# A change to a kernel

A Trainium2 kernel in raw Bass. Each change is traced through the code before it is run; then its result is given, and at the end why.

## The inputs

The reference program's inputs, by name, type and shape:

~~~text
x: float32 [2, 64, 1024]
ctx_4096: float32 [2, 1024, 1024]
L0_xattn_x1_scale: float32 [1]
L0_xattn_x1_zp: float32 [1]
L0_xattn_x2_scale: float32 [1]
L0_xattn_x2_zp: float32 [1]
L0_attn_wq: float32 [1024, 1024]
L0_attn_bq: float32 [1024]
L0_attn_wk: float32 [1024, 256]
L0_attn_bk: float32 [256]
L0_attn_wv: float32 [1024, 256]
L0_attn_bv: float32 [256]
L0_ffn_A: float32 [64, 16, 1024]
L0_ffn_B: float32 [64, 1024, 16]
L0_ffn_Wr: float32 [64, 1024]
L1_xattn_affine_w: float32 [16]
L1_xattn_affine_b: float32 [1]
L1_attn_Wq: float32 [1024, 1024]
L1_attn_Wk: float32 [1024, 256]
L1_attn_Wv: float32 [1024, 256]
L1_attn_Wo: float32 [1024, 1024]
L1_ffn_route_w: float32 [8, 1024]
L1_ffn_A: float32 [8, 16, 1024]
L1_ffn_Bw: float32 [8, 1024, 16]
~~~

## The kernel

This version passes the check below. Parts that the changes do not touch are left out, as marked.

~~~python
from contextlib import ExitStack
import numpy as np
import concourse.bass as bass
from concourse import mybir
F32 = mybir.dt.float32
BF16 = mybir.dt.bfloat16
U32 = mybir.dt.uint32
ALU = mybir.AluOpType
ACT = mybir.ActivationFunctionType
AX = mybir.AxisListType
P = 128
NB = 2
S = 64
D = 1024
KT = D // P
HALF = 512
H, KV, DH = 32, 8, 32
DKV = KV * DH
# ... lines 19 to 23 left out
LO, HI = 128, 8
EXPERTS, RANK = 64, 16
EXP1 = 8
SCALING0 = 2.0
QMAX = 255.0
QMID = 128.0
EPS = 1e-5
ATTN_SCALE = float(1.0 / np.sqrt(np.float32(DH)))
# ... lines 32 to 38 stand in the diff
MASKED = -1.0e30
NORM_OF = (0, 1, 2, 4, 5)
CHUNKS = tuple((i // 4, 2 * (i % 4), 2) for i in range(7)) + ((1, 6, 1), (1, 7, 1))
C_ID, C_COS, C_SIN, C_MASK, C_IOTA, C_PCOL, C_SELJ, C_SELK = 0, 128, 160, 192, 256, 264, 265, 273
C_ALL = 289
def shape_constants():
    c = np.zeros((P, C_ALL), np.float32)
    c[:, C_ID:C_ID + P] = np.eye(P, dtype=np.float32)
    half = DH // 2
    inv = (1.0 / np.float32(10000.0) ** (np.arange(half, dtype=np.float32) / np.float32(half))).astype(np.float32)
    pos = (np.arange(P) % S).astype(np.float32)
    ang = (pos[:, None] * inv[None, :]).astype(np.float32)
    c[:, C_COS:C_COS + DH] = np.tile(np.cos(ang), (1, 2))
    c[:, C_SIN:C_SIN + DH] = np.concatenate([-np.sin(ang), np.sin(ang)], axis=1)
    c[:, C_MASK:C_MASK + S] = np.where(np.arange(S)[None, :] <= pos[:, None], 0.0, MASKED)
    c[:, C_IOTA:C_IOTA + HI] = np.arange(HI)
    c[:, C_PCOL] = np.arange(P)
    f = np.arange(P) % S
# ... lines 57 to 61 left out
def build(nc, A, out):
    with ExitStack() as ctx:
        sems = {}
        def sem(name):
            if name not in sems:
                sems[name] = ctx.enter_context(nc.semaphore(name))
            return sems[name]
        def sb(name, shape, dt=F32):
            return ctx.enter_context(nc.sbuf_tensor(name, shape, dt))
        ring = sb("ring", [P, 4 * 2048])
        arc = sb("arc", [P, 8192])
        ard = sb("ard", [P, 8192])
        are = sb("are", [P, 12288])
        x = sb("x", [P, D])
        xn = sb("xn", [P, D])
        xnT = sb("xnT", [P, D])
        bufX = sb("bufX", [P, 2048])
        bufY = sb("bufY", [P, 2048])
        bufZ = sb("bufZ", [P, 1280])
        vsb = sb("vsb", [P, NB, DKV])
        hi_mask = sb("hi_mask", [P, TILES * NN, HI], U8)
        knn_d = sb("knn_d", [P, NPTS])
        knn_rows = sb("knn_rows", [P, KT * (EXP1 + P)])
        wrT = sb("wrT", [P, KT, EXPERTS])
        cst = sb("cst", [P, C_ALL])
        scal = sb("scal", [P, 24])
        sc2 = sb("sc2", [P, 16])
# ... lines 89 to 94 stand in the diff
        idx = sb("idx", [P, TILES, NN], U32)
        lo_part = sb("lo_part", [P, TILES * NN], U32)
        lof = sb("lof", [P, TILES * NN])
        hi_part = sb("hi_part", [P, TILES * NN], U32)
        loT = sb("loT", [P, len(GROUPS), P], BF16)
# ... lines 100 to 106 stand in the diff
        scale_row = bufY[0:1, 1536 + P:1540 + P]
        xout = bufX[:, 0:D]
        ident = cst[:, C_ID:C_ID + P]
        cosb = cst[:, C_COS:C_COS + DH]
        sinb = cst[:, C_SIN:C_SIN + DH]
        maskb = cst[:, C_MASK:C_MASK + S]
        iota8 = cst[:, C_IOTA:C_IOTA + HI]
        pcol = cst[:, C_PCOL:C_PCOL + 1]
        idle_pat = cst[:, C_ID:C_ID + P].bitcast(BF16)
        s1, z1, s2, z2 = (scal[:, i:i + 1] for i in range(4))
        r1, r2, d1, d2, ss = (sc2[:, i:i + 1] for i in range(5))
        banks = ctx.enter_context(nc.psum_tensor("banks", [P, 4 * NPTS], F32))
# ... lines 119 to 123 left out
        bank = [pair[i // 2][:, (i % 2) * HALF:(i % 2 + 1) * HALF] for i in range(8)]
        c2 = arc[:, :].bitcast(BF16).rearrange("p (b k n) -> p b k n", b=NB, k=KT)
        BT = arc[:, :].rearrange("p (c n) -> p c n", c=KT)
        Wo = arc[:, :].rearrange("p (k n) -> p k n", k=KT)
        AT = ard[:, :].rearrange("p (k n) -> p k n", k=KT)
# ... lines 129 to 173 left out
        def _(sp):
            def load(dst, src, name):
                sp.dma_start(dst, src).then_inc(sem(name), 16)
# ... lines 177 to 181 left out
            sp.wait_ge(sem("ld_cst"), 16)
# ... lines 183 to 190 left out
            sp.wait_ge(sem("ctx_quant"), 5)
# ... lines 192 to 195 left out
            for i in range(4):
                sp.wait_ge(sem("prep_filled"), 4 * i + 4)
                load(slot[i].rearrange("p (k n) -> p k n", k=16),
                     A["L0_ffn_B"].rearrange("k (p i) r -> p k (i r)", i=8)[:, 16 * i:16 * i + 16, :], f"ld_b{i}")
            sp.wait_ge(sem("qkv_done"), 1)
            load(Wkv1[:, :, 0:DKV], A["L1_attn_Wk"].rearrange("(k p) n -> p k n", p=P), "ld_wk")
            load(Wkv1[:, :, DKV:2 * DKV], A["L1_attn_Wv"].rearrange("(k p) n -> p k n", p=P), "ld_wv")
            sp.wait_ge(sem("stats_ready"), 3)
# ... lines 204 to 206 left out
            def low_rows(i):
                t0, t1 = GROUPS[i]
                b, r = t0 // 8, slice((t0 % 8) * NN, (t0 % 8) * NN + (t1 - t0) * NN)
                sp.wait_ge(sem("loT_ready"), i + 1)
                sp.dma_start(lo_scratch[b, r, :], loT[0:(t1 - t0) * NN, i, :]).then_inc(sem("flat_done"), 16)
                sp.wait_ge(sem("flat_done"), 16 * (i + 1))
                sp.wait_ge(sem("prep_filled"), 24 + 8 * b)
# ... lines 214 to 216 left out
                         lo_scratch[b, 32 * c:32 * c + 32, :].rearrange("p n -> (p n)").partition_broadcast(P), f"row_done{q}")
            low_rows(0)
            sp.wait_ge(sem("h0_filled"), 2)
# ... lines 220 to 226 stand in the diff
                sp.dma_start(out_v[:, h * HALF:(h + 1) * HALF], xout[:, h * HALF:(h + 1) * HALF]).then_inc(sem("stored"), 16)
            sp.wait_ge(sem("stored"), 32)
        @block.tensor
        def _(pe):
            mm, tp = nc.tensor.matmul, nc.tensor.transpose
            def dist(t):
# ... lines 233 to 241 left out
                for h in range(2):
                    m = mm(dist_buf(t)[:, h * HALF:(h + 1) * HALF], q, knn_R[b][:, h * HALF:(h + 1) * HALF],
                           start=True, stop=True)
                m.then_inc(sem("dist_ready"), 1)
            def hold_clock(n, bk, low=0):
                for _ in range(n):
                    mm(bank[bk][low:P, 0:2 * P], idle_pat[:, low:P], idle_pat[:, :], start=True, stop=True)
# ... lines 249 to 252 left out
            def transpose_x(n):
                for h in range(2):
                    pe.wait_ge(sem("xn_ready"), 2 * NORM_OF[n] + h + 1)
# ... lines 256 to 261 left out
                    pe.wait_ge(sem("perm_ready"), (g - 16) // 2 + 1)
# ... lines 263 to 273 left out
            def preps(first, n, banks, at=()):
                for i in range(n):
                    if i in at:
                        dist(at[i])
                    if i >= len(banks):
                        pe.wait_ge(sem("prep_evac"), first + i - len(banks) + 1)
                    prep(first + i, banks[i % len(banks)])
# ... lines 281 to 307 left out
            def transpose_low(i):
                t0, t1 = GROUPS[i]
                pe.wait_ge(sem("lo_ready"), i + 1)
                tp(bank[LOW_BANK[i]][0:(t1 - t0) * NN, 0:P], lof[:, t0 * NN:t1 * NN], ident).then_inc(sem("loT_filled"), 1)
            def second_attention():
# ... lines 313 to 340 left out
                def values(u):
                    a, rp = u // 2, u % 2
                    pe.wait_ge(sem("v_ready"), 8)
# ... lines 344 to 401 left out
                for h in range(2):
                    out_projection(h, range(4, KT))
            def attention(l, at, prep_a, prep_b):
# ... lines 405 to 411 stand in the diff
                    m.then_inc(sem("wrT_filled"), 1)
                    preps(*prep_a, {7: 9})
                    pe.wait_ge(sem("prep_evac"), prep_a[0] + prep_a[1])
# ... lines 415 to 418 left out
                def scores(r):
                    for a in range(2):
                        for j in range(4):
                            for b in range(NB):
                                m = mm(bank[2 + r][S * b:S * b + S, (4 * a + j) * S:(4 * a + j + 1) * S],
                                       qT[32 * r:32 * r + 32, 4 * a + j, S * b:S * b + S],
                                       kTt[32 * r:32 * r + 32, a, S * b:S * b + S], start=True, stop=True)
# ... lines 426 to 434 left out
                pe.wait_ge(sem("v_ready"), 4)
                preps(*prep_b)
                probs_transposed(0)
                pe.wait_ge(sem("prep_evac"), prep_b[0] + prep_b[1])
                pe.wait_ge(sem("v_ready"), 4 * (l + 1))
# ... lines 440 to 455 left out
            mm(bank[4][:, 0:4], onesr[:, :], scale_row, start=True, stop=True).then_inc(sem("scal_spread"), 1)
# ... lines 457 to 482 left out
            hold_clock(10, 2)
# ... lines 484 to 488 left out
            hold_clock(10, 2)
            pe.wait_ge(sem("stats_ready"), 2)
            add_bias(2)
            add_bias(3)
# ... lines 493 to 499 stand in the diff
            hold_clock(6, 4)
            transpose_x(2)
            pe.wait_ge(sem("xnT_ready"), 8)
            for k in range(KT):
                m = mm(bank[6][:, 0:EXPERTS], xnTk[:, k, :], wrT[:, k, :], start=(k == 0), stop=(k == KT - 1))
            m.then_inc(sem("route_filled"), 1)
            for h in range(2):
                for k in range(KT):
# ... lines 508 to 510 left out
                        dist(11)
                    if h and k == 6:
                        dist(12)
# ... lines 514 to 525 stand in the diff
            pe.wait_ge(sem("hgT_ready"), 2)
            for h in range(2):
                for c in range(KT):
# ... lines 529 to 534 left out
                    m = mm(expert_out(h, 6), xnTk[:, c, :], BT[:, c, :].rearrange("p (i q) -> p i q", i=8)[:, :, 64 * h:64 * h + 64],
                           start=(c == 0), stop=(c == KT - 1))
                m.then_inc(sem("ffn0_filled"), 1)
            hold_clock(16, 5)
# ... lines 539 to 548 stand in the diff
                    transpose_low(3)
                elif p == 2:
                    pe.wait_ge(sem("dist_free"), TILES)
                elif p == 3:
                    pe.wait_ge(sem("loT_ready"), 4)
                pe.wait_ge(sem(f"onehot_set{p}"), 1)
# ... lines 555 to 575 stand in the diff
                    m = tp(bank[2 + h][:, k * P:(k + 1) * P], a1raw[:, (4 * h + k) * P:(4 * h + k + 1) * P], ident)
                m.then_inc(sem("f1_filled"), 1)
            pe.wait_ge(sem("perm_ready"), 9)
            for h in range(2):
                for i in range(4):
                    m = tp(bank[6 + h][:, i * P:(i + 1) * P], permuted[8][:, (4 * h + i) * P:(4 * h + i + 1) * P], ident)
                m.then_inc(sem("f1_filled"), 1)
            for k in range(KT):
                m = tp(bank[0][:, k * EXP1:(k + 1) * EXP1], rwraw[:, k * P:(k + 1) * P], ident[0:EXP1, 0:EXP1])
            m.then_inc(sem("f1_filled"), 1)
            hold_clock(8, 1)
# ... lines 587 to 591 left out
            hold_clock(26, 2)
# ... lines 593 to 598 left out
            pe.wait_ge(sem("wh_ready"), 1)
            tp(bank[7][:, 0:P], xn[:, 0:P], ident).then_inc(sem("whT_filled"), 1)
# ... lines 601 to 605 left out
        def _(act):
            cp = nc.scalar.copy
# ... lines 608 to 613 left out
            def permute(u):
# ... lines 615 to 618 left out
                        act.wait_ge(sem("perm_ready"), 4)
# ... lines 620 to 622 left out
                cp(permuted[u].rearrange("p (i k r) -> p i k r", i=8, k=8), src).then_inc(sem("perm_ready"), 1)
            def evac_preps(first, n, banks):
                for i in range(n):
                    g, bk = first + i, banks[i % len(banks)]
                    act.wait_ge(sem("prep_filled"), g + 1)
                    s, j = (g // 4) % 4, g % 4
                    if g < 16:
                        dst = AT[:, 2 * j:2 * j + 2, 256 * s:256 * s + 256]
                        src = bank[bk][:, :].rearrange("p (k n) -> p k n", k=2)
                    else:
                        dst = BT[:, 2 * s + j // 2, (j % 2) * HALF:(j % 2 + 1) * HALF]
                        src = bank[bk][:, :]
                    cp(dst, src).then_inc(sem("prep_evac"), 1)
            def attention(l, prep_a, prep_b):
                if prep_a:
                    act.wait_ge(sem("wrT_filled"), 1)
                    cp(wrT[:, :, :].rearrange("p k e -> p (k e)"), bank[4][:, :]).then_inc(sem("wrT_ready"), 1)
                    evac_preps(*prep_a)
                def evac_v():
                    act.wait_ge(sem("qkv_done"), l + 1)
                    for b in range(NB):
                        for dup in range(2):
                            cp(vsb[S * dup:S * dup + S, b, :], bank[7][S * b:S * b + S, 0:DKV]).then_inc(sem("v_ready"), 1)
                for h in range(2):
                    act.wait_ge(sem("qT_filled"), 2 * l + h + 1)
                    cp(bufZ[:, h * HALF:(h + 1) * HALF], bank[2 + h][:, :]).then_inc(sem("qkT_ready"), 1)
                act.wait_ge(sem("kT_filled"), l + 1)
                cp(bufZ[:, D:D + 2 * P], bank[6][:, 0:2 * P]).then_inc(sem("qkT_ready"), 1)
                evac_v()
                def exponentials(r):
                    act.wait_ge(sem("scores_shifted"), 4 * l + r + 1)
                    p = bufY[:, r * HALF:(r + 1) * HALF]
                    nc.scalar.activation(p, p, ACT.Exp, scale=ATTN_SCALE).then_inc(sem("probs_ready"), 1)
                def evac_probs(r):
                    act.wait_ge(sem("PT_filled"), 4 * l + r + 1)
                    cp(bufX[:, r * HALF:(r + 1) * HALF], bank[2 + r][:, :]).then_inc(sem("PT_ready"), 1)
                permute(0)
                permute(1)
                exponentials(0)
                exponentials(1)
                evac_preps(*prep_b)
                exponentials(2)
                exponentials(3)
                for r in range(4):
                    evac_probs(r)
            def load(dst, src, name):
                act.dma_start(dst, src).then_inc(sem(name), 16)
# ... lines 670 to 686 left out
            nc.scalar.activation(quant_x, xn[:, :], ACT.Relu, bias=z1, scale=r1).then_inc(sem("x_quant"), 1)
# ... lines 688 to 690 left out
            for h in range(2):
                act.wait_ge(sem("xnT_filled"), h + 1)
                for b in range(NB):
                    src = bank[NORM_BANK[0] + h][:, :].rearrange("p (k m) -> p k m", k=4)[:, :, S * b:S * b + S]
                    cp(c1T[:, 4 * h:4 * h + 4, b, S * b:S * b + S], src).then_inc(sem("xnT_ready"), 1)
            for i in range(3, 6):
                scale_ctx(i)
            def column_sums(b):
                act.wait_ge(sem("xattn0_filled"), b + 1)
                o, s = S * b, S * (1 - b)
                for h in range(2):
                    nc.scalar.activation(bufX[o:o + S, h * HALF:(h + 1) * HALF], bank[4 + 2 * b + h][s:s + S, :],
                                         ACT.Copy, scale=sc2[s:s + S, 2:3]).then_inc(sem("colsum_ready"), 1)
# ... lines 704 to 709 left out
            def evac_stage(n):
                for h in range(2):
                    act.wait_ge(sem("xnT_filled"), 2 * n + h + 1)
                    cp(xnT[:, h * HALF:(h + 1) * HALF], bank[NORM_BANK[n] + h][:, :]).then_inc(sem("xnT_ready"), 1)
            evac_stage(1)
            for i, (o, n) in enumerate(((0, HALF), (HALF, HALF), (0, DKV))):
                act.wait_ge(sem("k_filled") if i == 2 else sem("q_filled"), 1 if i == 2 else i + 1)
# ... lines 717 to 723 stand in the diff
                n = (GROUPS[i][1] - GROUPS[i][0]) * NN
                act.wait_ge(sem("loT_filled"), i + 1)
                cp(loT[0:n, i, :], bank[LOW_BANK[i]][0:n, 0:P]).then_inc(sem("loT_ready"), 1)
            act.wait_ge(sem("route_top"), 1)
            nc.scalar.activation(rt[:, 256:320], rt[:, 0:64], ACT.Exp, bias=rstd[:, 2:3]).then_inc(sem("route_exp"), 1)
# ... lines 729 to 752 stand in the diff
                cp(w1T[:, 4 * h:4 * h + 4, EXP1:EXP1 + P], bank[2 + h][:, :].rearrange("p (k n) -> p k n", k=4))\
                    .then_inc(sem("f1_evac"), 1)
            for h in range(2):
                act.wait_ge(sem("f1_filled"), h + 3)
                cp(BT1[:, h * HALF:(h + 1) * HALF], bank[6 + h][:, :]).then_inc(sem("f1_evac"), 1)
            act.wait_ge(sem("f1_filled"), 5)
            cp(w1T[:, :, 0:EXP1], bank[0][:, 0:KT * EXP1].rearrange("p (k n) -> p k n", k=KT)).then_inc(sem("f1_evac"), 1)
            evac_stage(3)
            def queries(a):
                act.wait_ge(sem("qT_filled"), 3 + a)
                cp(bufZ[:, a * HALF:(a + 1) * HALF], bank[4 + a][:, :]).then_inc(sem("qkT_ready"), 1)
            def exponentials(u):
                act.wait_ge(sem("scores_shifted"), 4 + u + 1)
                p = bufY[:, u * HALF:(u + 1) * HALF]
                nc.scalar.activation(p, p, ACT.Exp, scale=ATTN_SCALE).then_inc(sem("probs_ready"), 1)
            def evac_probs(u):
                act.wait_ge(sem("PT_filled"), 4 + u + 1)
                cp(bufX[:, PT_AT[u] * HALF:(PT_AT[u] + 1) * HALF].rearrange("p (r m) -> p r m", r=2),
                   half_of(u)).then_inc(sem("PT_ready"), 1)
            def evac_heads(a):
                act.wait_ge(sem("oT_filled"), a + 1)
                cp(xnT[:, a * HALF:(a + 1) * HALF], bank[0 if a else 4][:, :]).then_inc(sem("oT_ready"), 1)
            act.wait_ge(sem("kT_filled"), 2)
# ... lines 776 to 784 stand in the diff
            evac_probs(1)
            queries(1)
            evac_heads(0)
# ... lines 788 to 794 left out
            cp(xnTk[:, 0, :], bank[7][:, 0:P]).then_inc(sem("whT_ready"), 1)
        @block.vector
        def _(dve):
            v = nc.vector
            chain = [0]
            def link(ins):
                chain[0] += 1
                ins.then_inc(sem("dve_chain"), 1)
# ... lines 803 to 808 stand in the diff
                    meanwhile()
                dve.wait_ge(sem("rstd_ready"), n + 1)
                for h in range(2):
                    c = slice(h * HALF, (h + 1) * HALF)
                    ins = v.tensor_scalar(xn[:, c], x[:, c], mv[:, 0:1], rstd[:, 0:1], ALU.subtract, ALU.mult)
                    ins.then_inc(sem("xn_ready" if n else "xn_normal"), 1)
                return ins
# ... lines 816 to 825 left out
            def second_max(t):
                dve.wait_ge(sem("dist_free"), t + 1)
                v.max(v8[:, 1, :], knn_d[:, :]).then_inc(sem("max_done"), 1)
            def second_index(t):
                dve.wait_ge(sem("max_done"), 2 * t + 2)
                v.max_index(idx[:, t, 8:16], v8[:, 1, :], knn_d[:, :]).then_inc(sem("tile_done"), 1)
# ... lines 832 to 837 left out
            def index_parts(i):
                t0, t1 = GROUPS[i]
                c = slice(t0 * NN, t1 * NN)
                ib = idx[:, t0:t1, :].rearrange("p t k -> p (t k)")
                dve.wait_ge(sem("tile_done"), t1)
                v.tensor_scalar(lo_part[:, c], ib, LO - 1, None, ALU.bitwise_and)
                link(v.tensor_scalar(hi_part[:, c], ib, 7, None, ALU.logical_shift_right))
                v.tensor_copy(lof[:, c], lo_part[:, c]).then_inc(sem("lo_ready"), 1)
                n = (t1 - t0) * NN
                v.tensor_tensor(hi_mask[:, c, :], hi_part[:, c].unsqueeze(2).to_broadcast([P, n, HI]),
                                iota8.unsqueeze(1).to_broadcast([P, n, HI]), ALU.is_equal).then_inc(sem("hi_mask_set"), 1)
            def onehot(q):
                b, c = q // 4, q % 4
                dve.wait_ge(sem(f"row_done{q}"), 16)
                a = LOb[b][:, 4096 * c:4096 * c + 4096]
                v.tensor_scalar(a, a, pcol, None, ALU.is_equal).then_inc(sem(f"onehot_set{q}"), 1)
            def rope(src, lo, g):
                hd, nr = DH // 2, src.shape[1] // (g * DH)
                ps = src.rearrange("p (r j d) -> p r j d", j=g, d=DH)
                flat, prod = bufX[:, lo:lo + nr * g * DH], bufZ[:, lo:lo + nr * g * DH]
                dst = flat.rearrange("p (j r d) -> p r j d", j=g, d=DH)
# ... lines 859 to 867 stand in the diff
                second_index(4)
                first_index(5)
                take_out(5)
                for t in range(5, 9):
                    advance(t)
                sdv = sden[:, :].rearrange("p (a r j) -> p r a j", a=2, r=4)
                for r in range(4):
                    dve.wait_ge(sem("scores_filled"), r + 1)
                    ps = bank[2 + r][:, :].rearrange("p (c m) -> p c m", c=8)
                    pd = bufY[:, r * HALF:(r + 1) * HALF].rearrange("p (c m) -> p c m", c=8)
                    mx = rt[:, 8 * r:8 * r + 8]
                    link(v.tensor_reduce(mx, ps, AX.X, ALU.max))
                    v.tensor_tensor(pd, ps, mx.unsqueeze(2).to_broadcast([P, 8, S]), ALU.subtract)\
                        .then_inc(sem("scores_shifted"), 1)
                second_max(9)
                for r in range(4):
                    dve.wait_ge(sem("probs_ready"), r + 1)
                    ins = v.tensor_reduce(sdv[:, r], bufY[:, r * HALF:(r + 1) * HALF].rearrange("p (a j m) -> p a j m", a=2, j=4),
                                          AX.X, ALU.add)
                link(ins)
                link(v.reciprocal(smx[:, :], sden[:, :]))
                first_max(10)
                for n in range(2):
                    dve.wait_ge(sem("attn_filled"), n + 1)
                    rd = smx[:, :].rearrange("p (a n g u) -> p n a g u", a=2, n=2, g=4)[:, n]
                    ov = xn[:, :].rearrange("p (a n g u d) -> p n a g u d", a=2, n=2, g=4, u=2)[:, n]
                    for u in range(2):
                        b = bank[(2 if n else 6) + u].rearrange("p (a n g d) -> p n a g d", a=2, n=2, g=4)[:, n]
                        for a in range(2):
                            ins = v.tensor_tensor(ov[:, a, :, u, :], b[:, a], rd[:, a, :, u].unsqueeze(2).to_broadcast([P, 4, DH]),
                                                  ALU.mult)
                    link(ins)
                    xs, xh = (t[:, :].rearrange("p (a n m) -> p n a m", a=2, n=2)[:, n] for t in (x, xn))
                    link(v.tensor_tensor(xs, xs, xh, ALU.add))
                    for a in range(2):
                        ins = v.bn_stats(stats[:, 2 * n + a, :], xs[:, a])
                link(ins)
            def features():
# ... lines 906 to 912 left out
                v.tensor_tensor(ptp[:, 2], left[:, :, :], ptp[:, 1], ALU.subtract).then_inc(sem("parts_ready"), 1)
# ... lines 914 to 919 left out
            def quantiser():
                dve.wait_ge(sem("scal_spread"), 1)
                link(v.tensor_copy(scal[:, 0:4], bank[4][:, 0:4]))
                v.reciprocal(sc2[:, 0:1], s1).then_inc(sem("scal_ready"), 1)
                v.reciprocal(sc2[:, 1:2], s2).then_inc(sem("scal_ready"), 1)
                v.tensor_scalar(sc2[:, 2:3], z1, -1.0, QMID, ALU.mult, ALU.add).then_inc(sem("scal_ready"), 1)
                v.tensor_scalar(sc2[:, 3:4], z2, -1.0, QMID, ALU.mult, ALU.add).then_inc(sem("scal_ready"), 1)
                v.tensor_tensor(sc2[:, 4:5], s1, s2, ALU.mult).then_inc(sem("scal_ready"), 1)
# ... lines 928 to 948 left out
            dve.wait_ge(sem("xn_ready"), 2)
# ... lines 950 to 955 left out
            for b in range(NB):
# ... lines 957 to 966 left out
                for h in range(2):
                    dve.wait_ge(sem("colsum_ready"), 2 * b + h + 1)
                    ins = v.scalar_tensor_tensor(out=bufX[o:o + S, D + h * HALF:D + (h + 1) * HALF],
                                                 in0=bank[4 + 2 * b + h][o:o + S, :], scalar=sc2[o:o + S, 7:8],
                                                 in1=bufX[o:o + S, h * HALF:(h + 1) * HALF], op0=ALU.add, op1=ALU.add)
                    if b:
                        link(ins)
                        xs = x[:, h * HALF:(h + 1) * HALF]
                        link(v.scalar_tensor_tensor(out=xs, in0=bufX[:, D + h * HALF:D + (h + 1) * HALF], scalar=ss,
                                                    in1=xs, op0=ALU.mult, op1=ALU.add))
                        ins = statistics(h)
                if b == 0:
                    ins.then_inc(sem("sum0_free"), 1)
            link(ins)
            normalise(1, lambda: second_max(3))
            first_max(4)
            second_index(3)
            first_index(4)
            take_out(4)
            second_max(4)
            dve.wait_ge(sem("ld_cst"), 16)
            dve.wait_ge(sem("ld_affine"), 32)
# ... lines 989 to 1003 stand in the diff
            link(v.max(v8[:, 3, :], s1_))
            link(v.match_replace(s2_, v8[:, 3, :], s1_, LOWEST))
            link(v.tensor_tensor(sel, s2_, s, ALU.not_equal))
            index_parts(0)
            dve.wait_ge(sem("route_exp"), 1)
# ... lines 1009 to 1015 stand in the diff
                dve.wait_ge(sem("h0_filled"), h + 1)
                if h == 0:
                    dve.wait_ge(sem("xnT_ready"), 8)
                v.tensor_tensor(xn[:, h * HALF:(h + 1) * HALF].rearrange("p (e r) -> p e r", r=RANK),
                                bank[4 + h][:, :].rearrange("p (e r) -> p e r", r=RANK),
                                G[:, 32 * h:32 * h + 32].unsqueeze(2).to_broadcast([P, 32, RANK]), ALU.mult)\
                    .then_inc(sem("hg_ready"), 1)
            gated(0)
            second_index(10)
            first_index(11)
            take_out(11)
            second_max(11)
            first_max(12)
            gated(1)
            second_index(11)
# ... lines 1031 to 1034 left out
            def mixed_experts(h):
                dve.wait_ge(sem("ffn0_filled"), h + 1)
                xv = x[:, h * HALF:(h + 1) * HALF]
                link(v.scalar_tensor_tensor(out=xv, in0=bank[6 + h][:, :], scalar=sc2[:, 11:12], in1=xv, op0=ALU.mult, op1=ALU.add))
                return statistics(h)
            first_max(13)
            second_index(12)
            first_index(13)
            take_out(13)
            second_max(13)
            first_max(14)
            second_index(13)
            index_parts(2)
            first_index(14)
            take_out(14)
            second_max(14)
            mixed_experts(0)
            first_max(15)
            second_index(14)
# ... lines 1054 to 1062 stand in the diff
            link(v.tensor_copy(tpart[:, 0, :], tbl[:, 0, :]))
            link(v.tensor_tensor(tbl[:, 1, :], tbl[:, 0, :], tpart[:, 0, :], ALU.subtract))
# ... lines 1065 to 1070 stand in the diff
                m = 2 * NN * (p1 - p0)
                to = R[:, u, b, n4:n4 + 2 * (p1 - p0), :, :].rearrange("p n k j -> p (n k) j")
                o = NPTS * ((p0 + 2) % 4)
                got = banks[:, o:o + m * 32].rearrange("p (m h j) -> p m h j", h=HI, j=4)
                at = hi_mask[:, 2 * NN * p0:2 * NN * p1, :]
                dve.wait_ge(sem("gather_filled"), p1)
                for h in range(HI):
                    ins = v.copy_predicated(to, at[:, :, h:h + 1].to_broadcast([P, m, 4]), got[:, :, h, :])
                    if h < HI - 1:
# ... lines 1080 to 1103 stand in the diff
                pd = bufY[:, u * HALF:(u + 1) * HALF].rearrange("p (c m) -> p c m", c=8)
                mx = rt[:, 8 * u:8 * u + 8]
                link(v.tensor_tensor(pd.rearrange("p (r j) m -> p r j m", r=2), half_of(u).rearrange("p r (j m) -> p r j m", j=4),
                                     maskb.unsqueeze(1).unsqueeze(1).to_broadcast([P, 2, 4, S]), ALU.add))
                link(v.tensor_reduce(mx, pd, AX.X, ALU.max))
                v.tensor_tensor(pd, pd, mx.unsqueeze(2).to_broadcast([P, 8, S]), ALU.subtract)\
                    .then_inc(sem("scores_shifted"), 1)
            def divide(a):
                for u in (2 * a, 2 * a + 1):
                    dve.wait_ge(sem("probs_ready"), 4 + u + 1)
                    ins = v.tensor_reduce(sden[:, 8 * u:8 * u + 8], bufY[:, u * HALF:(u + 1) * HALF].rearrange("p (c m) -> p c m", c=8),
                                          AX.X, ALU.add)
                link(ins)
                link(v.reciprocal(smx[:, 16 * a:16 * a + 16], sden[:, 16 * a:16 * a + 16]))
                dve.wait_ge(sem("attn_filled"), 3 + a)
                v.tensor_tensor(xn[:, a * HALF:(a + 1) * HALF].rearrange("p (s u d) -> p u s d", s=8, u=2),
                                pair[3][:, :].rearrange("p (u a s d) -> p u a s d", u=2, a=2, s=8)[:, :, a],
                                rden[:, a].unsqueeze(3).to_broadcast([P, 2, 8, DH]), ALU.mult).then_inc(sem("heads_ready"), 1)
            dve.wait_ge(sem("k_filled"), 2)
            rope(bank[6][:, 0:DKV], D, 1)
# ... lines 1124 to 1133 left out
            for h in range(2):
                dve.wait_ge(sem("wo_filled"), h + 1)
                xs = x[:, h * HALF:(h + 1) * HALF]
# ... lines 1137 to 1154 stand in the diff
                v.tensor_tensor(xo, bank[4 + h][:, :], xv, ALU.add)\
                    .then_inc(sem("out_ready"), 1)
        @block.gpsimd
        def _(pool):
# ... lines 1159 to 1162 left out
            g.memset(rstd[:, 1:2], -0.5).then_inc(sem("ones_set"), 1)
            g.memset(c1T[:, :, :, :].rearrange("p k b m -> p (k b m)"), 1.0).then_inc(sem("c1T_ones"), 1)
            def power(n):
                pool.wait_ge(sem("stats_ready"), n + 1)
                g.tensor_scalar(veps[:, :], mv[:, 1:2], EPS, None, ALU.add).then_inc(sem("veps_ready"), 1)
                pool.wait_ge(sem("veps_ready"), n + 1)
                g.tensor_tensor(rstd[:, 0:1], veps[:, :], rstd[:, 1:2], ALU.pow).then_inc(sem("rstd_ready"), 1)
# ... lines 1170 to 1173 left out
            for i, (b, k, n) in enumerate(CHUNKS):
                if i == 1:
                    pool.wait_ge(sem("x_quant"), 1)
                    g.tensor_scalar(xn[:, :], quant_x, 1.0, -QMID, ALU.mult, ALU.add).then_inc(sem("xn_ready"), 2)
                pool.wait_ge(sem("ctx_quant"), i + 1)
                g.tensor_scalar(c2[:, b, k:k + n, :].rearrange("p k n -> p (k n)"), quant[:, i % 2, 0:n * D], 1.0,
                                -QMID, ALU.mult, ALU.add).then_inc(sem("c2_ready"), 1)
            power(1)
            parts = [0]
            def rope(src, lo, g):
                hd, nr = DH // 2, src.shape[1] // (g * DH)
                ps = src.rearrange("p (r j d) -> p r j d", j=g, d=DH)
                flat, prod = bufX[:, lo:lo + nr * g * DH], bufZ[:, lo:lo + nr * g * DH]
                dst = flat.rearrange("p (j r d) -> p r j d", j=g, d=DH)
                a = prod.rearrange("p (j r d) -> p r j d", j=g, d=DH)
                def table(t, w):
                    return t.unsqueeze(1).unsqueeze(1).to_broadcast([P, nr, g, w])
                nc.gpsimd.tensor_tensor(a, ps, table(cosb, DH), ALU.mult).then_inc(sem("rope_part"), 1)
                nc.gpsimd.tensor_tensor(dst[:, :, :, 0:hd], ps[:, :, :, hd:DH], table(sinb[:, 0:hd], hd), ALU.mult).then_inc(sem("rope_part"), 1)
                nc.gpsimd.tensor_tensor(dst[:, :, :, hd:DH], ps[:, :, :, 0:hd], table(sinb[:, hd:DH], hd), ALU.mult).then_inc(sem("rope_part"), 1)
                parts[0] += 3
                pool.wait_ge(sem("rope_part"), parts[0])
                nc.gpsimd.tensor_tensor(flat, flat, prod, ALU.add).then_inc(sem("rope_done"), 1)
            for i, (o, n, j) in enumerate(((0, HALF, 4), (HALF, HALF, 4), (0, DKV, 1))):
                pool.wait_ge(sem("qk_copied"), i + 1)
# ... lines 1199 to 1218 left out
~~~

## The check

Each version is built for the chip and then run in the instruction-level simulator with its race detector on. The run must end, and the outputs must be finite and agree with the reference within bounds. A version can fail by a data race, a semaphore race, a deadlock, NaN or inf, wrong values, a read of memory that it has not written, or a refusal by the build. The simulator fills memory that was never written with NaN and refuses most reads of bytes that still belong to an earlier tile. The race detector takes semaphore waits and drains, with what follows from them, as order. Queue order serves between TensorE's matmuls and transposes, except in the row-tile case below; on another engine it does not order a compute instruction's write after an earlier compute instruction's read, whatever the distance. It also counts as data races, when nothing orders them, two engines on one PSUM bank and 32-partition quadrant, reads included; two matmuls from different row tiles of one tiling mode into one bank and quadrant; and two Pool instructions in which different Q7 cores both read or both write the same 16 partitions, the cores being counted from each operand's start partition. A wait on an engine's compute instruction covers its earlier compute instructions. Most reads of SBUF or PSUM bytes last written under another tensor's name are refused, padding included.

## Change 1, to the kernel above

~~~diff
--- before.py
+++ after.py
@@ -32,7 +32,7 @@
 LOWEST = -3.0e38
 U8 = mybir.dt.uint8
 PAIRS = TILES // 2
-PICKS = ((0, 2), (2, 4), (4, 6), (6, 7), (7, 8))
+PICKS = ((0, 2), (2, 4), (4, 5), (5, 6), (6, 7), (7, 8))
 GROUPS = ((0, 8), (8, 12), (12, 14), (14, 16))
 LOW_BANK = (7, 4, 2, 3)
 NORM_BANK = (4, 2, 2, 2, 2)
@@ -89,6 +89,7 @@
         stats = sb("stats", [P, 4, 6])
         mv = sb("mv", [P, 2])
         rstd = sb("rstd", [P, 3])
+        rot = sb("rot", [P, 2 * DH])
         smx = sb("smx", [P, H])
         sden = sb("sden", [P, H])
         v8 = sb("v8", [P, 4, 8])
@@ -100,7 +101,7 @@
         rt = sb("rt", [P, 6 * EXPERTS])
         tbl = bufZ[:, 0:192].rearrange("p (t c) -> p t c", t=3)
         tpart = sb("tpart", [P, 3, 64], BF16)
-        wsel = sb("wsel", [P, 24])
+        wsel = sb("wsel", [P, 32])
         veps = sb("veps", [P, 1])
         bperm = sb("bperm", [P, 2 * HALF])
         onesr = bufY[0:1, 1536:1536 + P]
@@ -220,7 +221,7 @@
             load(Wq1, A["L1_attn_Wq"].rearrange("(k p) n -> p k n", p=P), "ld_wq")
             for i in range(1, len(GROUPS)):
                 low_rows(i)
-            sp.wait_ge(sem("picked"), 4)
+            sp.wait_ge(sem("picked"), 5)
             load(Wo, A["L1_attn_Wo"].rearrange("(k p) n -> p k n", p=P), "ld_wo")
             for h in range(2):
                 sp.wait_ge(sem("out_ready"), h + 1)
@@ -405,7 +406,7 @@
                 qkv(l, at)
                 if prep_a:
                     pe.wait_ge(sem("ld_wr"), 16)
-                    pe.wait_ge(sem("qk_copied"), 1)
+                    pe.wait_ge(sem("qk_copied"), 2)
                     for k in range(KT):
                         m = tp(bank[4][:, k * EXPERTS:(k + 1) * EXPERTS], wrraw[:, k * P:(k + 1) * P],
                                ident[0:EXPERTS, 0:EXPERTS])
@@ -493,7 +494,7 @@
             hold_clock(9, 2)
             transpose_x(1)
             pe.wait_ge(sem("xnT_ready"), 6)
-            attention(0, {(0, 4): 5, (1, 3): 6, (2, 2): 7, (3, 6): 8}, (0, 8, (2, 3)), (8, 2, (6, 7)))
+            attention(0, {(0, 4): 5, (1, 3): 6, (2, 2): 7, (3, 6): 8}, (0, 8, (2, 3, 5)), (8, 2, (6, 7)))
             preps(10, 6, (4, 5))
             pe.wait_ge(sem("prep_evac"), 16)
             pe.wait_ge(sem("stats_ready"), 3)
@@ -514,12 +515,11 @@
                     m = mm(bank[4 + h][:, :], xnTk[:, k, :], AT[:, k, h * HALF:(h + 1) * HALF],
                            start=(k == 0), stop=(k == KT - 1))
                 m.then_inc(sem("h0_filled"), 1)
-            preps(16, 16, (2, 3), {7: 13})
-            pe.wait_ge(sem("prep_evac"), 32)
+            preps(16, 16, (2, 3, 6, 7), {7: 13})
             pe.wait_ge(sem("hg_ready"), 2)
             for h in range(2):
                 for c in range(4):
-                    m = tp(bank[2 + h][:, c * P:(c + 1) * P], xn[:, (4 * h + c) * P:(4 * h + c + 1) * P], ident)
+                    m = tp(bank[4 + h][:, c * P:(c + 1) * P], xn[:, (4 * h + c) * P:(4 * h + c + 1) * P], ident)
                 m.then_inc(sem("hgT_filled"), 1)
             dist(14)
             pe.wait_ge(sem("loT_ready"), 1)
@@ -539,10 +539,16 @@
             pe.wait_ge(sem("xn_ready"), 8)
             pe.wait_ge(sem("wsel_ready"), 1)
             for hi in range(HI):
-                m = mm(bank[6][:, 8 * hi:8 * hi + 8], xn[:, hi * LO:(hi + 1) * LO], wsel[:, 16:24], start=True, stop=True)
+                m = mm(bank[6][:, 8 * hi:8 * hi + 8], xn[:, hi * LO:(hi + 1) * LO], wsel[:, 24:32], start=True, stop=True)
             m.then_inc(sem("table_filled"), 1)
             pe.wait_ge(sem("loT_ready"), 2)
             pe.wait_ge(sem("table_ready"), 1)
+            R = bufY[:, 0:D].rearrange("p (u m j) -> p u j m", u=2, j=4)
+            def rows_transposed(u):
+                pe.wait_ge(sem("picked"), len(PICKS) if u else 4)
+                for j in range(4):
+                    m = tp(bank[4 + u][:, j * P:(j + 1) * P], R[:, u, j, :], ident)
+                m.then_inc(sem("mixed_filled"), 1)
             for p in range(PAIRS):
                 b = p // 4
                 if p == 1:
@@ -555,21 +561,16 @@
                 if p >= 4:
                     pe.wait_ge(sem("picked"), 1 if p < 6 else 2)
                 for g in (2 * p, 2 * p + 1):
+                    if g == 15:
+                        rows_transposed(0)
                     for kk in range(NN):
                         blk = (g % 8) * NN + kk
                         for part in range(3):
                             m = mm(bank[(g + 4) % 8][:, kk * 32:(kk + 1) * 32], LOb[b][:, blk * P:(blk + 1) * P],
                                    tpart[:, part, 32 * b:32 * b + 32], start=(part == 0), stop=(part == 2))
                 m.then_inc(sem("gather_filled"), 1)
-            R = bufY[:, 0:D].rearrange("p (u m j) -> p u j m", u=2, j=4)
-            for u in range(2):
-                pe.wait_ge(sem("picked"), len(PICKS) if u else 3)
-                for j in range(4):
-                    m = tp(bank[4 + j // 2][:, (j % 2) * 256 + u * P:(j % 2) * 256 + (u + 1) * P], R[:, u, j, :], ident)
-                    if u and j % 2:
-                        m.then_inc(sem("mixed_filled"), 1)
-                if u == 0:
-                    hold_clock(10, 6)
+            hold_clock(10, 6)
+            rows_transposed(1)
             pe.wait_ge(sem("ld_f1"), 48)
             for h in range(2):
                 for k in range(4):
@@ -717,7 +718,7 @@
                 if i == 2:
                     act.wait_ge(sem("rope_done"), 1)
                 cp(xn[:, o:o + n], bank[4 + i][:, 0:n]).then_inc(sem("qk_copied"), 1)
-            attention(0, (0, 8, (2, 3)), (8, 2, (6, 7)))
+            attention(0, (0, 8, (2, 3, 5)), (8, 2, (6, 7)))
             evac_preps(10, 6, (4, 5))
             evac_stage(2)
             def evac_low(i):
@@ -729,24 +730,25 @@
             evac_low(0)
             for u in range(2, 8):
                 permute(u)
-            evac_preps(16, 16, (2, 3))
+            evac_preps(16, 16, (2, 3, 6, 7))
             for h in range(2):
                 act.wait_ge(sem("hgT_filled"), h + 1)
-                cp(xnT[:, h * HALF:(h + 1) * HALF], bank[2 + h][:, :]).then_inc(sem("hgT_ready"), 1)
+                cp(xnT[:, h * HALF:(h + 1) * HALF], bank[4 + h][:, :]).then_inc(sem("hgT_ready"), 1)
             act.wait_ge(sem("ld_f1"), 48)
             permute(8)
-            def onehot(q):
+            def onehot(n, q):
                 act.wait_ge(sem(f"row_done{q}"), 16)
                 a = LOb[q // 4][:, 4096 * (q % 4):4096 * (q % 4) + 4096]
                 nc.scalar.activation(a, a, ACT.Square, bias=pcol, scale=-1.0).then_inc(sem("squared"), 1)
-                act.wait_ge(sem("squared"), q + 1)
+                act.wait_ge(sem("squared"), n + 1)
                 nc.scalar.activation(a, a, ACT.Relu, bias=1.0, scale=-1.0).then_inc(sem(f"onehot_set{q}"), 1)
-            onehot(0)
+            onehot(0, 0)
             evac_low(1)
-            onehot(1)
+            onehot(1, 1)
             evac_low(2)
-            onehot(2)
+            onehot(2, 2)
             evac_low(3)
+            onehot(3, 6)
             act.wait_ge(sem("dist_ready"), TILES)
             for h in range(2):
                 act.wait_ge(sem("f1_filled"), h + 1)
@@ -776,9 +778,11 @@
             cp(bufZ[:, D:D + 2 * P], bank[6][:, 256:512]).then_inc(sem("qkT_ready"), 1)
             queries(0)
             act.wait_ge(sem("qkv_done"), 2)
+            act.wait_ge(sem("rstd_ready"), 5)
             for b in range(NB):
                 for dup in range(2):
-                    cp(vsb[S * dup:S * dup + S, b, :], bank[7][S * b:S * b + S, 0:DKV]).then_inc(sem("v_ready"), 1)
+                    nc.scalar.activation(vsb[S * dup:S * dup + S, b, :], bank[7][S * b:S * b + S, 0:DKV], ACT.Copy,
+                                         scale=rstd[S * b:S * b + S, 0:1]).then_inc(sem("v_ready"), 1)
             exponentials(0)
             exponentials(1)
             evac_probs(0)
@@ -803,6 +807,12 @@
                 dve.wait_ge(sem("dve_chain"), chain[0])
             def statistics(h, view=None):
                 return v.bn_stats(stats[:, h, :], x[:, h * HALF:(h + 1) * HALF] if view is None else view)
+            def centre(n, parts=2):
+                v.bn_aggr(mv[:, :], stats[:, 0:parts, :]).then_inc(sem("stats_ready"), 1)
+                dve.wait_ge(sem("stats_ready"), n + 1)
+                for h in range(2):
+                    c = slice(h * HALF, (h + 1) * HALF)
+                    v.tensor_scalar(xn[:, c], x[:, c], mv[:, 0:1], None, ALU.subtract).then_inc(sem("xn_ready"), 1)
             def normalise(n, meanwhile=None, parts=2):
                 v.bn_aggr(mv[:, :], stats[:, 0:parts, :]).then_inc(sem("stats_ready"), 1)
                 if meanwhile:
@@ -859,9 +869,9 @@
                 a = prod.rearrange("p (j r d) -> p r j d", j=g, d=DH)
                 def table(t, w):
                     return t.unsqueeze(1).unsqueeze(1).to_broadcast([P, nr, g, w])
-                v.tensor_tensor(a, ps, table(cosb, DH), ALU.mult)
-                v.tensor_tensor(dst[:, :, :, 0:hd], ps[:, :, :, hd:DH], table(sinb[:, 0:hd], hd), ALU.mult)
-                link(v.tensor_tensor(dst[:, :, :, hd:DH], ps[:, :, :, 0:hd], table(sinb[:, hd:DH], hd), ALU.mult))
+                v.tensor_tensor(a, ps, table(rot[:, 0:DH], DH), ALU.mult)
+                v.tensor_tensor(dst[:, :, :, 0:hd], ps[:, :, :, hd:DH], table(rot[:, DH:DH + hd], hd), ALU.mult)
+                link(v.tensor_tensor(dst[:, :, :, hd:DH], ps[:, :, :, 0:hd], table(rot[:, DH + hd:2 * DH], hd), ALU.mult))
                 v.tensor_tensor(flat, flat, prod, ALU.add).then_inc(sem("rope_done"), 1)
             def attention():
                 first_max(5)
@@ -989,15 +999,16 @@
             link(v.tensor_tensor(wsel[:, 0:16], cst[:, C_SELK:C_SELK + NN], scal[:, 4:20], ALU.mult))
             link(v.tensor_reduce(sc2[:, 8:9], wsel[:, 0:16], AX.X, ALU.add))
             v.tensor_scalar(wsel[:, 16:24], cst[:, C_SELJ:C_SELJ + 8], sc2[:, 8:9], None, ALU.mult)\
-                .then_inc(sem("wsel_ready"), 1)
+                .then_inc(sem("wsel_set"), 1)
             attention()
-            normalise(2, parts=4)
+            centre(2, parts=4)
             second_index(9)
             first_index(10)
             take_out(10)
             s, s1_, s2_, sel, ex, G = (rt[:, 64 * i:64 * i + 64] for i in range(6))
+            dve.wait_ge(sem("rstd_ready"), 3)
             dve.wait_ge(sem("route_filled"), 1)
-            link(v.tensor_copy(s, bank[6][:, 0:EXPERTS]))
+            link(v.tensor_scalar(s, bank[6][:, 0:EXPERTS], rstd[:, 0:1], None, ALU.mult))
             link(v.max(v8[:, 2, :], s))
             link(v.match_replace(s1_, v8[:, 2, :], s, LOWEST))
             v.tensor_scalar(rstd[:, 2:3], v8[:, 2, 0:1], -1.0, None, ALU.mult).then_inc(sem("route_top"), 1)
@@ -1009,7 +1020,7 @@
             link(v.tensor_tensor(G, ex, sel, ALU.mult))
             link(v.tensor_reduce(sc2[:, 9:10], G, AX.X, ALU.add))
             link(v.reciprocal(sc2[:, 10:11], sc2[:, 9:10]))
-            link(v.tensor_scalar(sc2[:, 11:12], sc2[:, 10:11], SCALING0, None, ALU.mult))
+            link(v.tensor_scalar(sc2[:, 11:12], sc2[:, 10:11], SCALING0, rstd[:, 0:1], ALU.mult, ALU.mult))
             second_max(10)
             first_max(11)
             def gated(h):
@@ -1054,9 +1065,11 @@
             first_index(15)
             take_out(15)
             link(mixed_experts(1))
-            normalise(3, lambda: second_max(15))
-            second_index(15)
-            index_parts(3)
+            centre(3)
+            dve.wait_ge(sem("wsel_set"), 1)
+            dve.wait_ge(sem("rstd_ready"), 4)
+            v.tensor_scalar(wsel[:, 24:32], wsel[:, 16:24], rstd[:, 0:1], None, ALU.mult).then_inc(sem("wsel_ready"), 1)
+            second_max(15)
             dve.wait_ge(sem("table_filled"), 1)
             link(v.tensor_copy(tbl[:, 0, :].rearrange("p (b h j) -> p h b j", b=NB, h=HI),
                                bank[6][:, 0:64].rearrange("p (h b j) -> p h b j", h=HI, b=NB)))
@@ -1065,6 +1078,8 @@
             link(v.tensor_copy(tpart[:, 1, :], tbl[:, 1, :]))
             link(v.tensor_tensor(tbl[:, 2, :], tbl[:, 1, :], tpart[:, 1, :], ALU.subtract))
             v.tensor_copy(tpart[:, 2, :], tbl[:, 2, :]).then_inc(sem("table_ready"), 1)
+            second_index(15)
+            index_parts(3)
             R = bufY[:, 0:D].rearrange("p (u b n k j) -> p u b n k j", u=2, b=NB, n=4, k=NN)
             def pick(p0, p1):
                 b, u, n4 = p0 // 4, (p0 // 2) % 2, 2 * (p0 % 2)
@@ -1080,24 +1095,28 @@
                         link(ins)
                 ins.then_inc(sem("picked"), 1)
             dve.wait_ge(sem("hi_mask_set"), len(GROUPS))
+            def neighbours(u):
+                dve.wait_ge(sem("mixed_filled"), u + 1)
+                xs = x[:, :].rearrange("p (j u m) -> p u j m", j=4, u=2)[:, u]
+                link(v.scalar_tensor_tensor(out=xs, in0=bank[4 + u][:, :].rearrange("p (j m) -> p j m", j=4), scalar=scal[:, 20:21],
+                                            in1=xs, op0=ALU.add, op1=ALU.add))
+                return statistics(u, xs)
             onehot(3)
             onehot(4)
             onehot(5)
             pick(*PICKS[0])
-            onehot(6)
             pick(*PICKS[1])
             onehot(7)
             pick(*PICKS[2])
             pick(*PICKS[3])
             pick(*PICKS[4])
-            for h in range(2):
-                dve.wait_ge(sem("mixed_filled"), h + 1)
-                xs = x[:, h * HALF:(h + 1) * HALF]
-                ins = v.scalar_tensor_tensor(out=xs, in0=bank[4 + h][:, :], scalar=scal[:, 20:21], in1=xs, op0=ALU.add, op1=ALU.add)
-                link(ins)
-                ins = statistics(h)
-            link(ins)
-            normalise(4)
+            neighbours(0)
+            pick(*PICKS[5])
+            link(neighbours(1))
+            centre(4)
+            dve.wait_ge(sem("rstd_ready"), 5)
+            v.tensor_scalar(rot[:, :], cst[:, C_COS:C_COS + 2 * DH], rstd[:, 0:1], None, ALU.mult).then_inc(sem("rot_set"), 1)
+            dve.wait_ge(sem("rot_set"), 1)
             rden = smx[:, :].rearrange("p (a s u) -> p a u s", a=2, u=2)
             def shift(u):
                 dve.wait_ge(sem("scores_filled"), 4 + u + 1)
@@ -1137,18 +1156,20 @@
                 link(v.tensor_tensor(xs, bank[4 + h][:, :], xs, ALU.add))
                 ins = statistics(h)
             link(ins)
-            normalise(5)
+            centre(5)
+            dve.wait_ge(sem("rstd_ready"), 6)
             dve.wait_ge(sem("h1_filled"), 1)
             lg = rt[:, 0:8]
-            link(v.tensor_copy(lg, bank[6][:, 0:EXP1]))
+            link(v.tensor_scalar(lg, bank[6][:, 0:EXP1], rstd[:, 0:1], None, ALU.mult))
             link(v.max(v8[:, 2, :], lg))
             link(v.max_index(idx[:, 0, 0:8], v8[:, 2, :], lg))
             link(v.tensor_copy(rt[:, 8:9], idx[:, 0, 0:1]))
             link(v.tensor_scalar(rt[:, 16:24], iota8, rt[:, 8:9], v8[:, 2, 0:1], ALU.is_equal, ALU.mult))
             dve.wait_ge(sem("xnT_ready"), 12)
-            v.tensor_tensor(xn[:, 0:P].rearrange("p (e r) -> p e r", r=RANK),
-                            bank[6][:, EXP1:EXP1 + P].rearrange("p (e r) -> p e r", r=RANK),
-                            rt[:, 16:24].unsqueeze(2).to_broadcast([P, EXP1, RANK]), ALU.mult).then_inc(sem("wh_ready"), 1)
+            v.scalar_tensor_tensor(out=xn[:, 0:P].rearrange("p (e r) -> p e r", r=RANK),
+                                   in0=bank[6][:, EXP1:EXP1 + P].rearrange("p (e r) -> p e r", r=RANK), scalar=rstd[:, 0:1],
+                                   in1=rt[:, 16:24].unsqueeze(2).to_broadcast([P, EXP1, RANK]), op0=ALU.mult, op1=ALU.mult)\
+                .then_inc(sem("wh_ready"), 1)
             for h in range(2):
                 dve.wait_ge(sem("ffn1_filled"), h + 1)
                 xv, xo = (t[:, h * HALF:(h + 1) * HALF] for t in (x, xout))
~~~

### Trace

1. The diff in order.
- PICKS goes from 5 to 6 entries. New tile `rot`; `wsel` widens to 32.
- SP waits `picked` 5 before loading Wo.
- PE waits `qk_copied` 2. prep_a uses banks (2, 3, 5).
- `preps(16, 16, ...)` moves to banks (2, 3, 6, 7), the `prep_evac` 32 wait goes, and hgT moves to banks 4/5.
- The table matmul reads `wsel[:, 24:32]`. `rows_transposed(u)` uses bank 4+u, with u=0 issued at g == 15.
- ACT mirrors the bank lists, takes onehot 6, and scales V by `rstd`.
- DVE: `centre` replaces `normalise` for norms 2 to 5, and `rstd` is folded into the router logits, sc2[11], wsel, rot, V and the last gate. Index parts 3 move after the table, `neighbours(u)` is added, and `rope` uses `rot`.

2. Picks. Pair p fills banks (2p+4)%8 and (2p+5)%8: p=0 has 4,5; p=3 has 2,3; p=5 has 6,7; p=7 has 2,3. Does `rows_transposed(0)` overwrite a bank still to be read? It waits `picked` 4, so picks (0,2), (2,4), (4,5), (5,6) are done. Bank 4 (pair 4) has been read, and R[:, 0] is complete for both b. Pick (5,6) needs `gather_filled` 6, which is incremented before g=14. No cycle. `hold_clock(10, 6)` writes bank 6, whose pair 5 was read by the fourth pick. `rows_transposed(1)` waits 6, and banks 2/3 are reused after that. SP's 5 for Wo (in `arc`) guards BT, which sits there; the LOb placement is left out. The old value was one below the pick count, and so is the new one.

3. Layout of x. Old column: (j//2)*512 + (j%2)*256 + u*128 + m = 256j + 128u + m. The new view `(j u m)` is the same. `statistics(u, xs)` gives `bn_stats` a [P, 4, 128] view; L0 attention issued one `bn_stats` per contiguous run instead. Whether the builder takes the 3-D view is not shown; this stays a small doubt.

4. `centre`. It writes xn before rstd exists. Each consumer waits: `rstd_ready` 3, 4, 5, 6 for norms 2 to 5. The next `bn_aggr` overwrites mv only after those waits, so Pool's read of mv is ordered. Algebra: logits times rstd; h0 is linear and sc2[11] carries rstd; the table contracts over partitions, so wsel scaled per partition is right; q and k get rstd through `rot` (columns 128 to 191, cos then sin); V gets it in the Copy; the last gate multiplies rstd once, with rt holding the scaled logit. xn's former readers are closed by `ffn0_filled`, `table_filled` and `wo_filled`. `rot` is written and waited on through `rot_set` before the rope.

5. prep_a on bank 5. Bank 5 held the second q half. ACT's second copy raises `qk_copied` to 2, and PE now waits for 2. prep 2 writes bank 5; prep 5 waits `prep_evac` 3. ACT uses the same i % 3. Closed.

6. One-hot 6 on ACT. `squared` is waited at 4 for its fourth call, and the count matches. `row_done6` needs `loT_ready` 3, raised earlier by `evac_low(2)`. `evac_low(3)` needs `lo_ready` 4, which DVE gives after `table_ready`; PE reaches `transpose_low(3)` at p=1 without needing one-hot 6. Closed.

7. `preps(16, 16, (2, 3, 6, 7), {7: 13})`. The first trips are i=0: g=16, bank 2; i=1: g=17, bank 3; i=2: g=18, bank 6; i=3: g=19, bank 7. The `prep_evac` wait starts at i=4 (value 17). The printed wait inside a prep is `perm_ready >= (g - 16) // 2 + 1`: 1, 1, 2, 2. ACT raised it to 2 by `permute(0)` and `permute(1)` inside attention(0), long before.

8. Bank 6 at g=18: does DVE still read the router logits there? DVE's order is the logits into s (linked), then `index_parts(0)`, which raises `lo_ready` 1. PE's `transpose_low(0)` waits for that. Its call is among left-out lines, but it must precede these preps: ACT runs `evac_low(0)`, which waits `loT_filled` 1, before `evac_preps(16, ...)`, and old prep 18 waited on that evacuation. The only unprinted place in this stretch is the three lines before `dist(11)` in the h0 loop. So the logit read comes before PE's prep 18. Closed.

9. Bank 7 at g=19. `LOW_BANK[0]` is 7, so `transpose_low(0)` writes bank 7 and ACT reads it with `cp(loT[0:n, i, :], bank[LOW_BANK[i]][0:n, 0:P])`, n = 128, all four quadrants. What makes prep 19 wait for that read? The read increments `loT_ready` to 1. PE's `pe.wait_ge(sem("loT_ready"), 1)` stands after `dist(14)`, after all 16 preps; there it protected the old first reuse of banks 6/7 by `expert_out`. Other routes from ACT after `evac_low(0)`: `perm_ready` 3 comes from `permute(2)`, first needed at g=20; `prep_evac` 17 is first needed at i=4. Both come after i=3. `dist(12)` may wait on DVE's `take_out`, but the last that DVE's path needs from ACT is `route_exp`, which ACT issues before `evac_low(0)`. SP's loT wait feeds no PE wait here.

10. So PE's write of bank 7 (prep 19) and ACT's read of bank 7 have no order by semaphore. The Trainium skill's PSUM page says a TensorE write with a ScalarE read on one bank and quadrant must be kept apart by semaphore and is not arbitrated by hardware. In time the copy may well finish first, but the detector counts order, not time. The three unseen lines have room for a two-line call and the `if` above `dist(11)`, leaving little space for a further wait; the body of `prep` is partly unseen.

11. Removed `prep_evac` 32: ffn0 reads BT and writes banks 6/7 after `hgT_ready` 2, which ACT raises after all evacuations. hgT in bank 4+h follows `hg_ready` 2, after DVE's reads. Both close.

12. Weighing: the bank 7 overlap is met on any schedule in an order-based detector, and the scaling algebra looks right. The 3-D `bn_stats` view is a lesser doubt about the build. The forecast is a data race between prep 19 and `evac_low(0)` on bank 7.

Verdict before the run: it fails with a data race (chance of passing: 17 in 100).

### Result

The version failed with a data race.

~~~text
PsumBankConflict: PSUM bank conflict (core 0): PE WRITE(banks) and the earlier Activation READ(banks) both use PSUM bank 7, partitions 0-31, and nothing orders them: the earlier instruction is Activation instruction #73 and engine PE is only synchronized with Activation instructions through #72.
Prior Instruction I-2085 : ACT TensorCopy wait:S[loT_filled]>=1 out=[dt.bfloat16@loT_set:[[512, 128], [1, 128]]] in=[dt.float32@banks_set+3584:[[4096, 128], [1, 128]]]  update:S[loT_ready]++1
Current Instruction I-649 :  PE Matmult wait:S[perm_ready]>=2 out=[dt.float32@banks_set+3584:[[4096, 128], [1, 128]]] in=[dt.float32@cst_set:[[289, 128], [1, 128]], dt.float32@are_set+1536:[[12288, 128], [1, 128]]] start_tensor_calc=True stop_tensor_calc=True is_transpose=True tile_size=(128, 128) tile_position=(0, 0) 
~~~

## Trying a fix

Step 9 found this. The PE write I-649, waiting `perm_ready` 2, is prep 19's first transpose into bank 7; the Activation read I-2085, instruction #73, is `evac_low(0)`. PE is covered only through #72. The repair makes PE wait for `loT_ready` 1 before these preps; the printed wait after `dist(14)` is too late.

~~~diff
--- before.py
+++ after.py
@@ -516,4 +516,5 @@
                            start=(k == 0), stop=(k == KT - 1))
                 m.then_inc(sem("h0_filled"), 1)
+            pe.wait_ge(sem("loT_ready"), 1)
             preps(16, 16, (2, 3, 6, 7), {7: 13})
             pe.wait_ge(sem("hg_ready"), 2)
~~~

The increment to `loT_ready` 1 sits on the very copy that reads bank 7, so the wait covers #73 and every quadrant. The copy needs only `loT_filled` 1; the transpose giving it must already stand before the preps, since ACT evacuates prep 16 behind that copy, so no cycle is likely. The banks and counts stay as changed. The remaining risk is a later fault, in the moved picks or the folded `rstd`, that this stop hid. Chance of passing: 86 in 100.

The patched version passed the check.

The pass confirms that the wait on `loT_ready` 1 closes the bank 7 race and that no deadlock follows; the patched version was not run on a chip. The patch cures the fault and keeps all four banks. It also holds preps 16 to 18, which do not touch bank 7, so their overlap with the copy is given up. A wait inside `preps` just before its fourth trip would be narrower. That `transpose_low(0)` stands before the preps was inferred about left-out lines.

## Why change 1 failed

The check's rule decides: two engines on one PSUM bank and 32-partition quadrant need an order. The Trainium skill's PSUM page agrees that a TensorE write and a ScalarE read there need a semaphore, because the hardware neither arbitrates nor stalls. Before the change these preps used banks 2 and 3 only, and the later wait preceded the reuse of bank 7 by `expert_out`. A chip is exposed if the two accesses overlap; whether its timing makes them do so was not run.

The trace in hindsight. Steps 9 and 10 decided it, and they hold. Steps 8 to 10 rested partly on left-out lines: the call to `transpose_low(0)`, the lines before `dist(11)` and part of the body of `prep`. The message bears out that none of them ordered PE after the copy. Step 3's doubt about the `[P, 4, 128]` view given to `bn_stats` is settled for the check: the patched version passes with that line unchanged. The closings in steps 2, 4, 5, 6, 8 and 11 agree with that pass.

To carry over. When a rotating list of PSUM banks is widened, take the first write to each added bank and find what orders it after the last access, read or write, by each other engine to a 32-partition quadrant of that bank that the write touches. A wait that stands after the loop, where the old first reuse was, does not order that first write.
